# Gated cross-attention followed by a gated top-2 mixture-of-experts feed-forward layer

A Trainium2 kernel in raw Bass, and a series of changes to it. Each change is traced through the code, then its result is given.

The kernel first walks 32 batch entries in chunks of four: TensorE projects, scores and routes, while ScalarE, VectorE and gpsimd normalise, rotate, take the softmax and choose two experts per token. Each token's row is scattered by gpsimd into `slots_dram`, grouped by expert, and the attention result is stored to `out` as the base. A second phase runs 72 tiles of 128 rows through rings of `R = 8` buffers: SP loads `xs`, TensorE multiplies by the expert weights, VectorE and ScalarE form `hh` and `ys`, and gpsimd scatters `ys` into `out` with an accumulating DMA. Explicit semaphores order the engines; `sent[r]` counts the landed scatters of ring slot `r`, starting from 16 that a small DMA of `pad_sb` contributes. The table `order` tells `send` whether a tile starts a new expert and must therefore wait for the tile just before it.

## The inputs

The reference program's inputs, by name, type and shape:

~~~text
x: float32 [32, 128, 128]
ctx_1024: float32 [32, 128, 128]
g_xattn: float32 [1]
g_ffn: float32 [1]
L0_xattn_Wq_w: float32 [128, 128]
L0_xattn_Wq_b: float32 [128]
L0_xattn_Wk_w: float32 [128, 128]
L0_xattn_Wk_b: float32 [128]
L0_xattn_Wv_w: float32 [128, 128]
L0_xattn_Wv_b: float32 [128]
L0_xattn_Wo_w: float32 [128, 128]
L0_xattn_Wo_b: float32 [128]
L0_ffn_norm_scale: float32 [128]
L0_ffn_w_router: float32 [8, 128]
L0_ffn_w_up: float32 [8, 704, 128]
L0_ffn_w_down: float32 [8, 128, 352]
~~~

## The kernel

This version passes the check below. Parts that the changes do not touch are left out, as marked.

~~~python
import concourse.bass as bass
import numpy as np
from concourse import mybir
from contextlib import ExitStack
F32 = mybir.dt.float32
BF16 = mybir.dt.bfloat16
U32 = mybir.dt.uint32
I32 = mybir.dt.int32
ALU = mybir.AluOpType
ACT = mybir.ActivationFunctionType
AX = mybir.AxisListType
B, S, D = 32, 128, 128
NH, DK = 16, 8
NI = NH // 2
E, H = 8, 352
CH = 4
NCH = B // CH
CT = CH * S
COMBO_Q = (0, 0, 0, 1, 1, 2)
COMBO_K = (0, 1, 2, 0, 1, 0)
SLOT = 8
NMAX = 2
ROWS = DK * SLOT - NMAX
STACKED = 16 * 2 * len(COMBO_Q)
HC = -(-H // 128)
EW = 2 * H + HC * D
CAP = B * S + 128
TRASH = E * CAP
TILE_BITS = (TRASH // 128).bit_length()
SLOTS = 128 * 2 ** TILE_BITS
R = 8
NT = -(-(2 * B * S + E * 127) // 128)
NT += -NT % R
RW = 132
NCA = 3 * 128
WARM1, WARM2 = 24, 12
PAD_ROW = B * S
SCORE_SCALE = float(1.0 / np.sqrt(np.float32(DK)))
def counts(value):
    return not isinstance(value, int) or value > 0
def apart(eng, sem):
    eng.sem_inc(sem, 1)
class Chain:
    def __init__(self, eng, sem, base):
        self.eng, self.sem, self.base, self.n = eng, sem, base, 0
    def link(self, ins):
        self.n += 1
        ins.then_inc(self.sem, 1)
        self.eng.wait_ge(self.sem, self.base + self.n)
def flamingo(nc, x, ctx_in, gates, consts, wqk, bqk, wv, bvb, wo, bob, nscale, wr, wup, wdn, tokrow, out):
    ctx = ExitStack()
    with ctx:
        def sb(name, shape, dt=F32):
            return ctx.enter_context(nc.sbuf_tensor(name, shape, dt))
        def sem(name):
            return ctx.enter_context(nc.semaphore(name))
        slots_dram = nc.dram_tensor("slots_dram", [SLOTS, RW], F32, kind="Internal").ap()
# ... lines 58 to 63 left out
        tile_no, place8 = con[0:E, 706:706 + NT], con[0:1, 706 + NT:706 + 2 * NT]
        order16 = con[0:1, 706 + 2 * NT:706 + 3 * NT]
        conb = sb("conb", [128, 3, 128], BF16)
        identb, upperb, onesb = conb[:, 0, :], conb[:, 1, :], conb[:, 2, :]
# ... lines 68 to 102 left out
        xr = sb("xr", [128, 2, CH, 2, RW])
        nTs = sb("nTs", [128, CT])
        sc, top = sb("sc", [128, CH, E]), sb("top", [128, CH, E])
        idx = sb("idx", [128, CH, E], U32)
        sub, ee = sb("sub", [128, CH, E]), sb("ee", [128, CH, E])
        m12 = sb("m12", [128, 2, CH, E])
        mb = sb("mb", [128, CH, E], BF16)
        carry = sb("carry", [128, E], BF16)
        cs = sb("cs", [128, E])
        tp, tm = sb("tp", [128, CH, E]), sb("tm", [128, 2, CH, E])
        slf = sb("slf", [128, 2, CH])
        slu = sb("slu", [128, 2, CH, 2], U32)
        sume, rsum = sb("sume", [128, CH]), sb("rsum", [128, CH])
        wf_sb = sb("wf_sb", [128, E * EW])
        cnt_i, nt_i = sb("cnt_i", [E, 1], I32), sb("nt_i", [E, 1], I32)
        ntf, tsf, tef, tc = (sb(n, [E, 1]) for n in ("ntf", "tsf", "tef", "tc"))
        s1, sel = sb("s1", [E, NT]), sb("sel", [E, NT])
        tabv = sb("tabv", [E, 3, NT])
        order = sb("order", [1, NT], I32)
        rows2 = sb("rows2", [1, NT // 2], I32)
        word = sb("word", [1, NT // 4], I32)
        shifted, odd = sb("shifted", [1, NT // 4 + 1, 4]), sb("odd", [1, NT // 2])
        w4, w3 = sb("w4", [1, NT // 4]), sb("w3", [1, NT // 4])
        padrow = sb("padrow", [1, E], I32)
        pad_sb = sb("pad_sb", [128, RW])
        xs = sb("xs", [128, R, RW])
        xT = sb("xT", [128, 2, 128])
        sg, hh = sb("sg", [128, 2, H]), sb("hh", [128, 2, H])
        hT = sb("hT", [128, 2, HC * 128])
        ys = sb("ys", [128, R, D])
        yi, yc = sb("yi", [128, R], U32), sb("yc", [128, R])
        bank = [ctx.enter_context(nc.psum_tensor(f"bank{i}", [128, 512], F32)) for i in range(8)]
        SB, STB, PVB, SMALL, HB, PR = bank[0:2], bank[2:4], bank[4], bank[5], bank[6], bank[7]
        PB = PR
        heads_ps = HB[:, :].rearrange("p (h d) -> p h d", h=NH)
        mT_ps = SMALL[0:NH, 256:384]
        NW0, NW1, NW2 = 3, 2, 5
# ... lines 140 to 165 left out
        tile_in = [sem(f"tile_in{r}") for r in range(R)]
        sent = [sem(f"sent{r}") for r in range(R)]
        f_x, f_up, f_hT, f_y = map(sem, ("f_x", "f_up", "f_hT", "f_y"))
        fa_x, fa_g, fa_y, fd_i, fd_h, fd_hT = map(sem, ("fa_x", "fa_g", "fa_y", "fd_i", "fd_h", "fd_hT"))
        d_rows = sem("d_rows")
        def tile_after(q, r, k):
            return q + (r + k) // R, (r + k) % R
        def is_tile(q, r):
            return not isinstance(q, int) or R * q + r < NT
        def there(n):
            return 0 <= n < NCH
        def real(b):
            return 0 <= b < B
        block = ctx.enter_context(nc.Block())
        @block.sync
        def _(sp):
            def load_x(n):
                sp.dma_start(x_sb[:, CH * n:CH * (n + 1), :], x[CH * n:CH * (n + 1), :, :].rearrange("b s d -> s b d"))\
                    .then_inc(x_in[n % 4], 16)
            def load_ctx(n):
                if n >= 2:
                    sp.wait_ge(pe_cT, n - 1)
                sp.dma_start(ctx_sb[:, n % 2, :, :], ctx_in[CH * n:CH * (n + 1), :, :].rearrange("b s d -> s b d"))\
                    .then_inc(ctx_in_[n % 2], 16)
            def stack(n, t, combos):
                for m in combos:
                    sp.dma_start((qs, ks)[t][m:128:SLOT, n % 2, :, :], parts[:, t, (COMBO_Q, COMBO_K)[t][m], :])\
                        .then_inc(stack_in[n % 2], 16)
            def stack_free(n):
                if n >= 2:
                    sp.wait_ge(pe_st, 16 * (n - 1))
            def stack_q_high(n):
                sp.wait_ge(a_hq, n + 1)
                stack(n, 0, (0, 1, 2))
            def stack_q_low(n):
                sp.wait_ge(a_mq, n + 1)
                stack(n, 0, (3, 4))
                sp.wait_ge(p_lq, n + 1)
                stack(n, 0, (5,))
            def stack_k_high(n):
                sp.wait_ge(a_hk, n + 1)
                stack(n, 1, (0, 3, 5))
            def stack_k_low(n):
                sp.wait_ge(a_mk, n + 1)
                stack(n, 1, (1, 4))
                sp.wait_ge(p_lk, n + 1)
                stack(n, 1, (2,))
# ... lines 213 to 219 left out
            def store(c):
                sp.wait_ge(a_base, c + 1)
                sp.dma_start(out[CH * c:CH * (c + 1), :, :].rearrange("b s d -> s b d"), x_sb[:, CH * c:CH * (c + 1), :])\
                    .then_inc(out_sem, 16)
# ... lines 224 to 271 left out
            for e in range(E // 2):
                row = sp.value_load(padrow[0:1, e:e + 1], min_val=0, max_val=TRASH - 128)
                sp.dma_start(slots_dram[bass.ds(row, 128), :], pad_sb[:, :]).then_inc(padded[0], 16)
            sp.wait_ge(d_tab, 1)
            def body(q):
                for r in range(R):
                    t = R * q + r
                    if r % 2 == 0:
                        pair = sp.value_load(rows2[0:1, bass.ds(R // 2 * q + r // 2, 1)], min_val=0, max_val=4 ** TILE_BITS - 1)
                    if isinstance(q, int) and q == 0 and r == 0:
                        sp.wait_ge(padded[0], 16 * (E // 2))
                        sp.wait_ge(padded[1], 16 * (E - E // 2))
                        sp.wait_ge(scattered[0], 16 + 128 * (NCH // 2))
                        sp.wait_ge(scattered[1], 16 + 128 * (NCH // 2))
                    row = ((pair >> (TILE_BITS * (r % 2))) & (2 ** TILE_BITS - 1)) * 128
                    if counts(t - R + 1):
                        sp.wait_ge(f_x, t - R + 1)
                    if counts(t - R + 1):
                        sp.wait_ge(fd_i, t - R + 1)
                    apart(sp, s_apart)
                    sp.dma_start(xs[:, r, :], slots_dram[bass.ds(row, 128), :]).then_inc(tile_in[r], 16)
            body(0)
            with sp.Fori(1, NT // R) as q:
                body(q)
            for r in range(R):
                sp.wait_ge(sent[r], 16 * (NT // R + 1))
        @block.gpsimd
        def _(pool):
            def power(n):
                pool.wait_ge(d_ve, n + 1)
                if n:
                    pool.wait_ge(a_xh, n)
                nc.gpsimd.tensor_tensor(rs[:, :], ve[:, :], mhalf[:, 0, :], ALU.pow).then_inc(p_rs, 1)
            def rotate_k(n):
                pool.wait_ge(a_cT, n + 1)
                if n:
                    pool.wait_ge(pe_k, n)
                for dst, tab in ((ka, cosT), (kb, sinT)):
                    last = nc.gpsimd.tensor_tensor(dst[:, :].rearrange("p (k s) -> p k s", k=CH),
                                                   cTs[:, :].rearrange("p (k s) -> p k s", k=CH),
                                                   tab.unsqueeze(1).to_broadcast([128, CH, S]), ALU.mult)
                last.then_inc(p_k, 1)
            def low(n, t):
                pool.wait_ge((a_mq, a_mk)[t], n + 1)
                nc.gpsimd.tensor_tensor(parts[:, t, 2, :], r1[:, t, :], parts[:, t, 1, :], ALU.subtract)\
                    .then_inc((p_lq, p_lk)[t], 1)
            def power2(c):
                pool.wait_ge(d_ve2, c + 1)
                nc.gpsimd.tensor_tensor(rs2[:, c % 2, :, :], ve2[:, :, :], mhalf[:, :, :], ALU.pow).then_inc(p_rs2, 1)
            def slots_ready(c):
                pool.wait_ge(d_slot, c + 1)
                pool.wait_ge(a_xn, c + 1)
                if c == NCH - 1:
                    pool.wait_ge(d_rows, 1)
                pool.wait_ge(d_cg, c + 1)
                apart(pool, p_apart)
            def scatter(c, k, kk):
                if k == 0 and kk == 0:
                    slots_ready(c)
                nc.gpsimd.indirect_dma_start(
                    out=slots_dram, out_offset=bass.IndirectOffsetOnAxis(ap=slu[:, c % 2, k, kk:kk + 1], axis=0),
                    in_=xr[:, c % 2, k, kk, :], in_offset=None).then_inc(scattered[c % 2], 16)
            def scatter_between(b, c, k):
                for kk in range(2):
                    pool.wait_ge(a_exp, 4 * b + 2 + 2 * kk)
                    scatter(c, k, kk)
            def scatter_rest(c, first):
                for k in range(first, CH):
                    for kk in range(2):
                        scatter(c, k, kk)
            pool.dma_start(tok_sb[:, :, :], tokrow).then_inc(scattered[1], 16)
            nc.gpsimd.memset(mhalf[:, :, :], -0.5).then_inc(zeroed, 1)
            pool.wait_ge(zeroed, 1)
            nc.gpsimd.memset(ks[:, 0, :, :].bitcast(U32), 0x3F803F80).then_inc(zeroed, 1)
            pool.wait_ge(zeroed, 2)
            power(0)
            nc.gpsimd.memset(pad_sb[:, :], 0.0).then_inc(zeroed, 1)
            pool.wait_ge(zeroed, 3)
            nc.gpsimd.memset(pad_sb[:, D:D + 1].bitcast(U32), PAD_ROW).then_inc(zeroed, 1)
            pool.wait_ge(zeroed, 4)
            pool.wait_ge(c_in, 16 * NW0)
            rotate_k(0)
            power(1)
            low(0, 0)
            low(0, 1)
            rotate_k(1)
            power(2)
            nc.gpsimd.memset(qs[:, 1, :, :].bitcast(U32), 0).then_inc(zeroed, 1)
            nc.gpsimd.memset(ks[:, 1, :, :].bitcast(U32), 0x3F803F80).then_inc(zeroed, 1)
            pool.dma_start(slots_dram[TRASH:TRASH + 128, :], pad_sb[:, :]).then_inc(scattered[0], 16)
            for r in range(R):
                pool.dma_start(slots_dram[TRASH + 128 + r:TRASH + 129 + r, :], pad_sb[0:1, :]).then_inc(sent[r], 16)
            low(1, 0)
            for b in range(B):
                c, u = b // CH, b % CH
                if u == 0:
                    if there(c + 1):
                        low(c + 1, 1)
                    if there(c - 3):
                        scatter_between(b, c - 3, 3)
                if u == 1:
                    if there(c - 1):
                        power2(c - 1)
                    if there(c - 2):
                        scatter_between(b, c - 2, 0)
                if u == 2:
                    if there(c + 2):
                        rotate_k(c + 2)
                    if there(c - 2):
                        scatter_between(b, c - 2, 1)
                if u == 3:
                    if there(c - 2):
                        scatter_between(b, c - 2, 2)
                    if there(c + 2):
                        low(c + 2, 0)
                    if there(c + 3):
                        power(c + 3)
            scatter_rest(NCH - 3, 3)
            power2(NCH - 1)
            scatter_rest(NCH - 2, 0)
            scatter_rest(NCH - 1, 0)
            def send(q):
                for r in range(R):
                    t = R * q + r
                    if counts(t):
                        landed = pool.value_load(order[0:1, bass.ds(t, 1)], min_val=16, max_val=16 * (NT // R + 1))
                        pool.wait_ge(sent[(r - 1) % R], landed)
                    if r >= 2 or counts(q):
                        pool.wait_ge(sent[(r - 2) % R], 16 * (q + (r - 2) // R + 2))
                    pool.wait_ge(fa_y, t + 1)
                    apart(pool, p_apart)
                    nc.gpsimd.indirect_dma_start(
                        out=out.rearrange("b s d -> (b s) d"), out_offset=bass.IndirectOffsetOnAxis(ap=yi[:, r:r + 1], axis=0),
                        in_=ys[:, r, :], in_offset=None, bounds_check=PAD_ROW - 1, oob_is_err=False, compute_op=ALU.add)\
                        .then_inc(sent[r], 16)
            for r in range(R):
                pool.wait_ge(sent[r], 16)
            pool.wait_ge(out_sem, 16 * NCH)
            pool.wait_ge(d_tab, 1)
            send(0)
            with pool.Fori(1, NT // R) as q:
                send(q)
        @block.scalar
        def _(act):
            def normalise(n):
                act.wait_ge(d_rs, n + 1)
                if n:
                    act.wait_ge(pe_xT, n)
                for k in range(CH):
                    last = nc.scalar.activation(xh[:, k, :], x_sb[:, CH * n + k, :], ACT.Identity,
                                                bias=nmr[:, k:k + 1], scale=rs[:, k:k + 1])
                last.then_inc(a_xh, 1)
            def transposed_x(n, ps):
                act.wait_ge(pe_xT, n + 1)
                if n:
                    act.wait_ge(d_q, n)
                nc.scalar.activation(xTs[:, :], ps[:, :], ACT.Copy).then_inc(a_xT, 1)
            def transposed_ctx(n, ps):
                act.wait_ge(pe_cT, n + 1)
                if n:
                    act.wait_ge(p_k, n)
                    act.wait_ge(pe_v, n)
                nc.scalar.activation(cTs[:, :], ps[:, :], ACT.Copy).then_inc(a_cT, 1)
            def high(n, t, ps):
                if n:
                    act.wait_ge(stack_in[(n - 1) % 2], STACKED * ((n - 1) // 2 + 1))
                act.wait_ge((pe_q, pe_k)[t], n + 1)
                nc.scalar.activation(parts[:, t, 0, :], ps[:, :], ACT.Identity, bias=bqk_sb[:, t:t + 1])\
                    .then_inc((a_hq, a_hk)[t], 1)
            def middle(n, t):
                act.wait_ge((d_rq, d_rk)[t], n + 1)
                nc.scalar.activation(parts[:, t, 1, :], r1[:, t, :], ACT.Copy).then_inc((a_mq, a_mk)[t], 1)
            def values(n, ps):
                act.wait_ge(pe_v, n + 1)
                if n >= 2:
                    act.wait_ge(pe_pv, 16 * (n - 1))
                nc.scalar.activation(v9[:, n % 2, :, :, 0:DK], ps[:, :].rearrange("p (k h d) -> p k h d", k=CH, h=NH),
                                     ACT.Copy).then_inc(a_v, 1)
# ... lines 450 to 455 left out
            def heads_out(b):
                act.wait_ge(pe_pv, 4 * b + 4)
                if b:
                    act.wait_ge(pe_heads, b)
                nc.scalar.activation(oT[:, :, :].rearrange("p g s -> p (g s)"), PVB[:, :], ACT.Copy).then_inc(a_oT, 1)
            def attended(b):
                act.wait_ge(pe_aT, b + 1)
                if b:
                    act.wait_ge(pe_o, b)
                nc.scalar.activation(onT[:, :], SMALL[:, 0:D], ACT.Copy).then_inc(a_aT, 1)
# ... lines 466 to 481 left out
            def rows_transposed(c):
                act.wait_ge(pe_nT, c + 1)
                if c:
                    act.wait_ge(pe_r, c)
                nc.scalar.activation(nTs[:, :], PR[:, :], ACT.Identity, scale=ns_sb[:, 0:1]).then_inc(a_nT, 1)
            def expert_exp(c):
                act.wait_ge(d_top, c + 1)
                nc.scalar.activation(ee[:, :, :], sub[:, :, :], ACT.Exp).then_inc(a_e, 1)
            def stack_k_first(combos):
                for m in combos:
                    act.dma_start(ks[m:128:SLOT, 0, :, :], parts[:, 1, COMBO_K[m], :]).then_inc(stack_in[0], 16)
# ... lines 493 to 561 left out
            for e in range(E // 2, E):
                row = act.value_load(padrow[0:1, e:e + 1], min_val=0, max_val=TRASH - 128)
                act.dma_start(slots_dram[bass.ds(row, 128), :], pad_sb[:, :]).then_inc(padded[1], 16)
            def rows_up(q, r):
                t = R * q + r
                act.wait_ge(f_x, t + 1)
                if counts(2 * (t - 1)):
                    act.wait_ge(f_up, 2 * (t - 1))
                nc.scalar.activation(xT[:, r % 2, :], bank[4][:, 0:128], ACT.Identity, scale=ns_sb[:, 0:1])\
                    .then_inc(fa_x, 1)
            def gate(q, r):
                t = R * q + r
                act.wait_ge(f_up, 2 * t + 1)
                if counts(t - 1):
                    act.wait_ge(fd_h, t - 1)
                nc.scalar.activation(sg[:, r % 2, :], bank[2 * (r % 2)][:, 0:H], ACT.Silu).then_inc(fa_g, 1)
            def result(q, r):
                t = R * q + r
                act.wait_ge(f_y, t + 1)
                if counts(q):
                    act.wait_ge(sent[r], 16 * (q + 1))
                act.wait_ge(fd_i, t + 1)
                nc.scalar.activation(ys[:, r, :], bank[6 + r % 2][:, 0:D], ACT.Identity, scale=yc[:, r:r + 1]).then_inc(fa_y, 1)
            for r in range(3):
                rows_up(0, r)
                if r:
                    gate(0, r - 1)
            def body(q):
                for r in range(R):
                    if is_tile(*tile_after(q, r, 3)):
                        rows_up(*tile_after(q, r, 3))
                    if is_tile(*tile_after(q, r, 2)):
                        gate(*tile_after(q, r, 2))
                    result(q, r)
            body(0)
            with act.Fori(1, NT // R - 1) as q:
                body(q)
            body(NT // R - 1)
        @block.vector
        def _(dve):
            def bias_parts():
                ch = Chain(dve, d_bo, 0)
                ch.link(nc.vector.tensor_tensor(bop[:, 0, :], SMALL[0:3, 0:D], bo_sb[:, :], ALU.add))
                ch.link(nc.vector.tensor_copy(bhigh[:, 0, :], bop[:, 0, :]))
                ch.link(nc.vector.tensor_tensor(bop[:, 1, :], bop[:, 0, :], bhigh[:, 0, :], ALU.subtract))
                ch.link(nc.vector.tensor_copy(bhigh[:, 1, :], bop[:, 1, :]))
                ch.link(nc.vector.tensor_tensor(bhigh[:, 2, :], bop[:, 1, :], bhigh[:, 1, :], ALU.subtract))
                ch.link(nc.vector.tensor_scalar(bop[:, 0, :], bhigh[:, 0, :], ident[0:3, 0:1], None, ALU.mult))
                ch.link(nc.vector.scalar_tensor_tensor(bop[:, 1, :], bhigh[:, 1, :], ident[0:3, 1:2], bop[:, 0, :],
                                                       ALU.mult, ALU.add))
                nc.vector.scalar_tensor_tensor(bop3[:, :], bhigh[:, 2, :], ident[0:3, 2:3], bop[:, 1, :], ALU.mult, ALU.add)\
                    .then_inc(d_bo, 1)
            def statistics(n):
                dve.wait_ge(x_in[n % 4], 16 * (n // 4 + 1))
                for k in range(CH):
                    last = nc.vector.bn_stats(st6[:, k, :], x_sb[:, CH * n + k, :])
                last.then_inc(d_stat, 1)
            def variance(n):
                dve.wait_ge(d_stat, 2 * n + 1)
                for k in range(CH):
                    last = nc.vector.bn_aggr(mv[:, k, :], st6[:, k, :])
                last.then_inc(d_stat, 1)
            def widen(n):
                dve.wait_ge(d_stat, 2 * n + 2)
                nc.vector.tensor_scalar(ve[:, :], mv[:, :, 1], 1e-5, None, ALU.add).then_inc(d_ve, 1)
            def shift(n):
                dve.wait_ge(p_rs, n + 1)
                nc.vector.scalar_tensor_tensor(nmr[:, :], mv[:, :, 0], -1.0, rs[:, :], ALU.mult, ALU.mult)\
                    .then_inc(d_rs, 1)
            def rotate_q(n):
# ... lines 632 to 634 left out
                for dst, tab in ((qa, cosT), (qb, sinT)):
                    last = nc.vector.tensor_tensor(dst[:, :].rearrange("p (k s) -> p k s", k=CH),
                                                   xTs[:, :].rearrange("p (k s) -> p k s", k=CH),
                                                   tab.unsqueeze(1).to_broadcast([128, CH, S]), ALU.mult)
                last.then_inc(d_q, 1)
            def remainder(n, t, ps):
# ... lines 641 to 643 left out
                nc.vector.scalar_tensor_tensor(r1[:, t, :], ps[:, :], bqk_sb[:, t:t + 1], parts[:, t, 0, :],
                                               ALU.add, ALU.subtract).then_inc((d_rq, d_rk)[t], 1)
            def maximum(b, g):
                dve.wait_ge(pe_s, 4 * b + g + 1)
                if g == 0 and b >= 2:
                    dve.wait_ge(pe_mT, b - 1)
                at = (g % 2) * NI + 4 * (g // 2)
                nc.vector.tensor_reduce(nmx[:, b % 2, at:at + 4], SB[g % 2][:, :].rearrange("p (h s) -> p h s", h=4),
                                        AX.X, ALU.max, negate=True).then_inc(d_max, 1)
            def maximum_high(b):
                dve.wait_ge(pe_mT, b + 1)
                if b >= 2:
                    dve.wait_ge(m_in[b % 2], 32 * (b // 2))
                nc.vector.tensor_copy(mTs[:, b % 2, 0, :], mT_ps).then_inc(d_mh, 1)
            def maximum_low(b):
                dve.wait_ge(d_mh, b + 1)
                nc.vector.tensor_tensor(mTs[:, b % 2, 1, :], mT_ps, mTs[:, b % 2, 0, :], ALU.subtract).then_inc(d_mT, 1)
            def sums(b):
                dve.wait_ge(pe_heads, b + 1)
                nc.vector.reciprocal(rc[:, :], heads_ps[:, :, DK]).then_inc(d_rc, 1)
            def divide(b):
# ... lines 665 to 667 left out
                nc.vector.tensor_tensor(on[:, :].rearrange("p (h d) -> p h d", h=NH), heads_ps[:, :, 0:DK],
                                        rc[:, :].unsqueeze(2).to_broadcast([128, NH, DK]), ALU.mult).then_inc(d_on, 1)
            def add_attention(b):
                dve.wait_ge(pe_o, b + 1)
                dve.wait_ge(a_xh, b // CH + 1)
                nc.vector.scalar_tensor_tensor(x_sb[:, b, :], SMALL[:, D:2 * D], tg[:, 0:1], x_sb[:, b, :],
                                               ALU.mult, ALU.add).then_inc(d_x1, 1)
            def statistics1(b):
                dve.wait_ge(d_x1, b + 1)
                nc.vector.bn_stats(st6b[:, b % CH, :], x_sb[:, b, :]).then_inc(d_bn, 1)
            def statistics2(c):
# ... lines 679 to 683 left out
                nc.vector.tensor_scalar(ve2[:, 0, :], mv2[:, :, 1], 1e-5, None, ALU.add)
                nc.vector.tensor_scalar(ve2[:, 1, :], mv2[:, :, 1], 1.0 + 1e-6, 1e-11, ALU.mult, ALU.add).then_inc(d_ve2, 1)
            def scales2(c):
                if c:
# ... lines 688 to 692 left out
                nc.vector.scalar_tensor_tensor(fbias[:, CH * c:CH * c + CH], mv2[:, :, 0], ntg[:, 0:1], rs2[:, c % 2, 0, :],
                                               ALU.mult, ALU.mult).then_inc(d_fs, 1)
            def last_rows():
                dve.wait_ge(d_sc2, NCH)
# ... lines 697 to 701 left out
            def take_scores(c):
                dve.wait_ge(pe_r, c + 1)
                if c:
                    dve.wait_ge(a_e, c)
                nc.vector.tensor_copy(sc[:, :, :], HB[:, 0:CH * E].rearrange("p (k e) -> p k e", k=CH)).then_inc(d_sc, 1)
            def choose_values(c):
                dve.wait_ge(d_sc, c + 1)
                for k in range(CH):
                    last = nc.vector.max(top[:, k, :], sc[:, k, :])
                last.then_inc(d_mx, 1)
# ... lines 712 to 717 left out
            def choose_masks(c):
                dve.wait_ge(d_top, c + 1)
                nc.vector.tensor_tensor(m12[:, :, :, :], iota4.unsqueeze(1).to_broadcast([128, 2, CH, E]),
                                        idx[:, :, 0:2].rearrange("p k a -> p a k").unsqueeze(3).to_broadcast([128, 2, CH, E]),
                                        ALU.is_equal).then_inc(d_m12, 1)
            def choose_sum(c):
                if c:
                    dve.wait_ge(pe_pos, c)
                dve.wait_ge(d_m12, c + 1)
                nc.vector.tensor_tensor(mb[:, :, :], m12[:, 0, :, :], m12[:, 1, :, :], ALU.add).then_inc(d_mb, 1)
            def take_positions(c):
                dve.wait_ge(pe_pos, c + 1)
                nc.vector.tensor_tensor(tp[:, :, :], HB[:, 64:64 + CH * E].rearrange("p (k e) -> p k e", k=CH), ebase4,
                                        ALU.add).then_inc(d_tp, 1)
            def place_rows(c):
                dve.wait_ge(d_tp, c + 1)
                nc.vector.tensor_tensor(tm[:, :, :, :], tp[:, :, :].unsqueeze(1).to_broadcast([128, 2, CH, E]),
                                        m12[:, :, :, :], ALU.mult)
                nc.vector.tensor_reduce(cs[:, :], mb[:, :, :].rearrange("p k e -> p e k"), AX.X, ALU.add).then_inc(d_sl, 1)
                dve.wait_ge(scattered[c % 2], 16 + 128 * (c // 2))
                nc.vector.tensor_copy(xr[:, c % 2, :, :, D:D + 1].bitcast(U32), tok_sb[:, CH * c:CH * c + CH, :].unsqueeze(3))
            def place(c):
                dve.wait_ge(d_sl, c + 1)
                nc.vector.tensor_tensor(carry[:, :], carry[:, :], cs[:, :], ALU.add)
                nc.vector.tensor_reduce(slf[:, :, :], tm[:, :, :, :], AX.X, ALU.add).then_inc(d_slf, 1)
            def place_numbers(c):
                dve.wait_ge(d_slf, c + 1)
                nc.vector.tensor_copy(slu[:, c % 2, :, :], slf[:, :, :].rearrange("p a k -> p k a")).then_inc(d_slot, 1)
            def probabilities(c, step):
                if step == 0:
                    dve.wait_ge(a_e, c + 1)
                    nc.vector.tensor_reduce(sume[:, :], ee[:, :, :], AX.X, ALU.add).then_inc(d_pr, 1)
                if step == 1:
                    dve.wait_ge(d_pr, 2 * c + 1)
# ... lines 752 to 780 left out
            dve.wait_ge(a_tg, 1)
            nc.vector.tensor_scalar(ntg[:, :], tg[:, 1:2], -1.0, None, ALU.mult).then_inc(d_ntg, 1)
            rotate_q(1)
            statistics(2)
# ... lines 785 to 801 left out
            for b in range(B + 2 * CH):
# ... lines 803 to 833 left out
                if real(b + 2):
                    maximum(b + 2, 2)
                if u == 0 and there(c - 2):
                    choose_masks(c - 2)
# ... lines 838 to 847 left out
                if real(b + 2):
                    maximum(b + 2, 3)
                if u == 3 and there(c + 3):
                    widen(c + 3)
# ... lines 852 to 864 left out
            dve.wait_ge(pe_cnt, 1)
            ch.link(nc.vector.tensor_scalar(cnt_i[:, :], PB[0:E, 0:1], 127.0, None, ALU.add))
            ch.link(nc.vector.tensor_scalar(nt_i[:, :], cnt_i[:, :], 7, None, ALU.arith_shift_right))
            nc.vector.tensor_tensor(padrow[:, :], PB[0:1, 8:8 + E], ebase4[0:1, 0, :], ALU.add)
            nc.vector.tensor_copy(ntf[:, :], nt_i[:, :]).then_inc(d_nt, 1)
            dve.wait_ge(pe_ts, 1)
            ch.link(nc.vector.tensor_copy(tsf[:, :], PB[0:E, 16:17]))
            nc.vector.scalar_tensor_tensor(tc[:, :], tsf[:, :], -1.0, exp_tile, ALU.mult, ALU.add)
            ch.link(nc.vector.tensor_tensor(tef[:, :], tsf[:, :], ntf[:, :], ALU.add))
            ch.link(nc.vector.tensor_scalar(s1[:, :], tile_no, tsf[:, 0:1], None, ALU.is_ge))
            ch.link(nc.vector.scalar_tensor_tensor(sel[:, :], tile_no, tef[:, 0:1], s1[:, :], ALU.is_lt, ALU.mult))
            nc.vector.scalar_tensor_tensor(tabv[:, 0, :], tile_no, tc[:, 0:1], sel[:, :], ALU.add, ALU.mult)
            nc.vector.tensor_scalar(tabv[:, 1, :], sel[:, :], exp_no, None, ALU.mult)
            nc.vector.scalar_tensor_tensor(tabv[:, 2, :], tile_no, tsf[:, 0:1], sel[:, :], ALU.is_equal, ALU.mult).then_inc(d_ts, 1)
            dve.wait_ge(pe_tab, 1)
            pairs = PB[0:1, 32:32 + NT].rearrange("p (n two) -> p n two", two=2)
            ch.link(nc.vector.tensor_scalar(odd[:, :], pairs[:, :, 1], float(TRASH // 128), float(2 ** TILE_BITS), ALU.add, ALU.mult))
            nc.vector.scalar_tensor_tensor(rows2[:, :], pairs[:, :, 0], float(TRASH // 128), odd[:, :], ALU.add, ALU.add)
            ch.link(nc.vector.tensor_tensor(shifted[:, 0:NT // 4, :].rearrange("p q r -> p (q r)"), PB[0:1, 32 + NT:32 + 2 * NT],
                                            place8, ALU.mult))
            nc.vector.scalar_tensor_tensor(order[:, :], PB[0:1, 32 + 2 * NT:32 + 3 * NT], 16.0, order16, ALU.mult, ALU.add)
            nc.vector.tensor_reduce(w4[:, :], shifted[:, 0:NT // 4, :], AX.X, ALU.add)
            ch.link(nc.vector.tensor_reduce(w3[:, :], shifted[:, 1:NT // 4 + 1, 0:3], AX.X, ALU.add))
            nc.vector.scalar_tensor_tensor(word[:, :], w3[:, :], float(8 ** 4), w4[:, :], ALU.mult, ALU.add).then_inc(d_tab, 1)
            def result_rows(q, r):
                t = R * q + r
                dve.wait_ge(tile_in[r], 16 * (q + 1))
                if counts(q):
                    dve.wait_ge(sent[r], 16 * (q + 1))
                nc.vector.tensor_copy(yi[:, r:r + 1], xs[:, r, D:D + 1].bitcast(U32))
                nc.vector.tensor_copy(yc[:, r:r + 1], xs[:, r, D + 1:D + 2]).then_inc(fd_i, 1)
            def hidden(q, r):
                t = R * q + r
                dve.wait_ge(fa_g, t + 1)
                dve.wait_ge(f_up, 2 * t + 2)
                if counts(t - 1):
                    dve.wait_ge(f_hT, t - 1)
                nc.vector.tensor_tensor(hh[:, r % 2, :], sg[:, r % 2, :], bank[2 * (r % 2) + 1][:, 0:H], ALU.mult)\
                    .then_inc(fd_h, 1)
            def hidden_down(q, r):
                t = R * q + r
                dve.wait_ge(f_hT, t + 1)
                if counts(t - 1):
                    dve.wait_ge(f_y, t - 1)
                nfull = H // 128 * 128
                nc.vector.tensor_copy(hT[:, r % 2, 0:nfull], bank[5][:, 0:nfull])
                nc.vector.tensor_copy(hT[0:H - nfull, r % 2, nfull:nfull + 128], bank[5][0:H - nfull, nfull:nfull + 128])\
                    .then_inc(fd_hT, 1)
# ... lines 913 to 917 left out
            def body(q):
                for r in range(R):
                    if is_tile(*tile_after(q, r, 2)):
                        hidden(*tile_after(q, r, 2))
                    if is_tile(*tile_after(q, r, 3)):
                        result_rows(*tile_after(q, r, 3))
                    if is_tile(*tile_after(q, r, 1)):
                        hidden_down(*tile_after(q, r, 1))
# ... lines 926 to 930 left out
        def _(pe):
            mm = nc.tensor.matmul
            def keep_warm(ps, n):
                for _ in range(n):
                    mm(ps[:, :], warm[:, 0:128], warm[:, :], start=True, stop=True)
# ... lines 936 to 1017 left out
            def transpose_maximum(b):
                pe.wait_ge(d_max, 4 * b + 4)
                if b >= 3:
                    pe.wait_ge(d_x1, b - 2)
                nc.tensor.transpose(mT_ps, nmx[:, b % 2, :], ident).then_inc(pe_mT, 1)
            def transpose_attended(b):
                pe.wait_ge(d_on, b + 1)
                pe.wait_ge(d_mT, min(b + 3, B))
                nc.tensor.transpose(SMALL[:, 0:D], on[:, :], ident).then_inc(pe_aT, 1)
            def project_out(b):
                pe.wait_ge(a_aT, b + 1)
                mm(SMALL[:, D:2 * D], onT[:, :], wo_sb[:, :], start=True, stop=False)
                mm(SMALL[:, D:2 * D], onesb[0:3, :], bop3[:, :], start=False, stop=True).then_inc(pe_o, 1)
# ... lines 1031 to 1134 left out
            mm(PB[0:E, 0:1], carry[:, :], onesb[:, 0:1], start=True, stop=True)
            mm(PB[0:1, 8:8 + E], onesb[:, 0:1], carry[:, :], start=True, stop=True).then_inc(pe_cnt, 1)
            pe.wait_ge(d_nt, 1)
            mm(PB[0:E, 16:17], upper[0:E, 0:E], ntf[:, :], start=True, stop=True).then_inc(pe_ts, 1)
            pe.wait_ge(d_ts, 1)
            mm(PB[0:1, 32:32 + 3 * NT], ones[0:E, 0:1], tabv[:, :, :].rearrange("p a t -> p (a t)"), start=True, stop=True)\
# ... lines 1141 to 1143 left out
            def experts_from(n):
                w = pe.value_load(word[0:1, bass.ds(n, 1)], min_val=0, max_val=8 ** 7 - 1)
                return [((w >> (3 * r)) & 7) * EW for r in range(7)]
# ... lines 1147 to 1152 left out
            def up(q, r, w):
# ... lines 1154 to 1157 left out
                mm(bank[2 * (r % 2)][:, 0:H], xT[:, r % 2, :], wf_sb[:, bass.ds(w + H, H)], start=True, stop=True)\
                    .then_inc(f_up, 1)
                mm(bank[2 * (r % 2) + 1][:, 0:H], xT[:, r % 2, :], wf_sb[:, bass.ds(w, H)], start=True, stop=True)\
                    .then_inc(f_up, 1)
            def transpose_hidden(q, r):
                t = R * q + r
                pe.wait_ge(fd_h, t + 1)
                if counts(t):
                    pe.wait_ge(fd_hT, t)
                for n in range(HC):
# ... lines 1168 to 1170 left out
            def down(q, r, w):
                t = R * q + r
                pe.wait_ge(fd_hT, t + 1)
                if counts(t - 1):
                    pe.wait_ge(fa_y, t - 1)
                for n in range(HC):
                    wide = min(128, H - 128 * n)
                    last = mm(bank[6 + r % 2][:, 0:D], hT[0:wide, r % 2, 128 * n:128 * n + 128],
                              wf_sb[0:wide, bass.ds(w + 2 * H + n * D, D)], start=(n == 0), stop=(n == HC - 1))
                last.then_inc(f_y, 1)
            first = experts_from(0)
# ... lines 1182 to 1188 left out
            def body(q):
                w = experts_from(2 * q)
                for r in range(R):
                    if r == 4:
                        w = experts_from(2 * q + 1)
                    down(q, r, w[r % 4])
                    if is_tile(*tile_after(q, r, 1)):
                        transpose_hidden(*tile_after(q, r, 1))
                    if is_tile(*tile_after(q, r, 4)):
                        transpose_tile(*tile_after(q, r, 4))
                    if is_tile(*tile_after(q, r, 3)):
                        up(*tile_after(q, r, 3), w[r % 4 + 3])
# ... lines 1201 to 1204 left out
def lay_out(inp):
    f = np.float32
    half = D // 2
    a = {k: np.asarray(v) for k, v in inp.items()}
    def stacked(w):
        return w.reshape(NI, 2, DK, -1).transpose(1, 2, 0, 3).reshape(NH * DK, -1)
    wq, wk = stacked(a["L0_xattn_Wq_w"]), stacked(a["L0_xattn_Wk_w"])
    wqk = np.stack([wq.T, np.roll(wq, half, axis=1).T, wk.T, np.roll(wk, half, axis=1).T], axis=1)
    bqk = np.concatenate([stacked(a["L0_xattn_Wq_b"]), stacked(a["L0_xattn_Wk_b"])], axis=1)
    pos = np.arange(1, S + 1, dtype=f)[:, None]
    theta = f(10000.0) ** (f(-2.0) * np.arange(half, dtype=f) / f(D))
    angle = pos * theta.astype(f)
    cos = np.repeat(np.cos(angle), 2, axis=1).T.astype(f)
    sin = np.repeat(np.sin(angle), 2, axis=1).T.astype(f)
    sin = np.concatenate([sin[half:], -sin[:half]])
    grid = np.arange(128)
    con = np.concatenate([
        np.eye(128, dtype=f), cos, sin, (grid[:, None] < grid[None, :]).astype(f), np.ones((128, 128), f),
        np.broadcast_to(np.tile(np.arange(E, dtype=f), CH), (128, CH * E)),
        np.broadcast_to(np.tile(np.arange(E, dtype=f) * f(CAP), CH), (128, CH * E)),
        grid[:, None].astype(f), ((grid[:, None] * CAP - TRASH) // 128).astype(f),
        np.broadcast_to(np.arange(NT, dtype=f), (128, NT)),
        np.broadcast_to(f(8) ** (np.arange(NT) % 4).astype(f), (128, NT)),
        np.broadcast_to((16 * (1 + np.maximum(np.arange(NT) - 1, 0) // R)).astype(f), (128, NT))], axis=1)
    tok = np.repeat((np.arange(B)[None, :] * S + grid[:, None])[:, :, None], 2, axis=2)
    r = np.broadcast_to
    order = np.array([2 * (4 * (g // 2) + k) + g % 2 for g in range(4) for k in range(4)])
    order = (order[:, None] * DK + np.arange(DK)[None, :]).reshape(-1)
    return dict(
        x=a["x"], ctx_in=a["ctx_1024"],
        gates=r(np.concatenate([a["g_xattn"], a["g_ffn"]])[None, :], (128, 2)), consts=con, wqk=wqk, bqk=bqk,
        wv=a["L0_xattn_Wv_w"].T[:, order], bvb=np.repeat(a["L0_xattn_Wv_b"][order][:, None], 3, axis=1),
        wo=a["L0_xattn_Wo_w"].T[order], bob=np.repeat(a["L0_xattn_Wo_b"][None, :], 3, axis=0),
        nscale=a["L0_ffn_norm_scale"][:, None], wr=a["L0_ffn_w_router"].T,
        wup=a["L0_ffn_w_up"].transpose(2, 0, 1).reshape(D, E * 2 * H),
        wdn=a["L0_ffn_w_down"].transpose(2, 0, 1).reshape(H, E * D),
        tokrow=tok.astype(np.uint32))
def kernel(**inputs):
    import concourse.bacc as bacc
    from concourse.bass_utils import run_bass_kernel_spmd
    nc = bacc.Bacc("TRN2", target_bir_lowering=False, num_devices=1)
    arrays, args = {}, {}
    for name, value in lay_out(inputs).items():
        value = np.ascontiguousarray(value)
        arrays[f"in_{name}"] = value
        args[name] = nc.dram_tensor(f"in_{name}", value.shape, mybir.dt.from_np(value.dtype), kind="ExternalInput").ap()
    args["out"] = nc.dram_tensor("out_0", (B, S, D), F32, kind="ExternalOutput").ap()
# ... lines 1252 to 1255 left out
~~~

## The check

Each version is built for the chip and then run in the instruction-level simulator with its race detector on. The run must end, and the outputs must be finite and agree with the reference within bounds. A version can fail by a data race (a PSUM bank conflict among them), a semaphore race, a deadlock, NaN or inf, wrong values, a read of memory that it has not written, or a refusal by the build. The simulator fills memory that was never written with NaN and refuses most reads of bytes that still belong to an earlier tile.

## Change 1, to the kernel above

~~~diff
--- before.py
+++ after.py
@@ -294,7 +294,7 @@
             with sp.Fori(1, NT // R) as q:
                 body(q)
             for r in range(R):
-                sp.wait_ge(sent[r], 16 * (NT // R + 1))
+                sp.wait_ge(sent[r], 16 * (NT // R))
         @block.gpsimd
         def _(pool):
             def power(n):
@@ -359,8 +359,6 @@
             nc.gpsimd.memset(qs[:, 1, :, :].bitcast(U32), 0).then_inc(zeroed, 1)
             nc.gpsimd.memset(ks[:, 1, :, :].bitcast(U32), 0x3F803F80).then_inc(zeroed, 1)
             pool.dma_start(slots_dram[TRASH:TRASH + 128, :], pad_sb[:, :]).then_inc(scattered[0], 16)
-            for r in range(R):
-                pool.dma_start(slots_dram[TRASH + 128 + r:TRASH + 129 + r, :], pad_sb[0:1, :]).then_inc(sent[r], 16)
             low(1, 0)
             for b in range(B):
                 c, u = b // CH, b % CH
~~~

The change removes the eight small DMAs from `pad_sb` that incremented each `sent[r]` before the expert phase, and lowers the final `sent[r]` wait on the sync queue by 16. Two things are to be checked: whether every wait on `sent[r]` ahead of and inside `send` can be met by increments that remain, and whether the thresholds in `result` and `result_rows` match the new counts.

With the `pad_sb` DMAs gone, the only `.then_inc(sent[r], 16)` left is on the scatter inside `send`, on the gpsimd queue. That queue still executes `pool.wait_ge(sent[r], 16)` for every `r` ahead of `send(0)`. At `r` = 0 the count is 0 against 16, and every increment stands behind the wait on the same queue, so gpsimd waits on itself.

The final SP wait of 144 fits nine scatters, but `result` and `result_rows` still ask for `16 * (q + 1)` where q scatters give 16 * q. This is a second fault; the gpsimd wait comes first, because it withholds even scatter 0. VectorE's `body(0)` at `r` = 5 calls `result_rows(1, 0)` and finds `sent[0]` at 0 against 32. It never reaches `hidden_down(0, 6)`, so `fd_hT` stays at 6 while `down(0, 6)` needs 7. `f_y` then stays at 6 while ScalarE's `result(0, 6)` needs 7, and SP stops with `fd_i` at 8 against 9. No queue can move: a deadlock.

Verdict: it deadlocks.

Result: the version deadlocked.

~~~text
DeadlockException: Deadlock detected!
simulate(): machine quiescent with 7 timeline(s) still parked — deadlock:
  Core 0: PL waits for an instruction of its own.
  The program has branches, so an instruction said to be still to come may never run.
  Core 0: PL is stuck at I-1122 (EventSemaphore, just after kernel.py:331): sent0 (Sem211) is 0 and must be >= 16. PL I-1130 (DMACopy, kernel.py:401) would add 16, but comes 7 instructions after this wait, on the same engine; 1 more instruction would add to it.
  Core 0: ACT is stuck at I-2495 (EventSemaphore, just before kernel.py:582): f_y (Sem222) is 6 and must be >= 7. PE I-7981 (Matmult, kernel.py:1176) would add 1, but comes 8 instructions after I-7954, where PE is stuck; 17 more instructions would add to it.
[cut]
~~~

## Change 2, to the kernel above

~~~diff
--- before.py
+++ after.py
@@ -404,8 +404,6 @@
                         out=out.rearrange("b s d -> (b s) d"), out_offset=bass.IndirectOffsetOnAxis(ap=yi[:, r:r + 1], axis=0),
                         in_=ys[:, r, :], in_offset=None, bounds_check=PAD_ROW - 1, oob_is_err=False, compute_op=ALU.add)\
                         .then_inc(sent[r], 16)
-            for r in range(R):
-                pool.wait_ge(sent[r], 16)
             pool.wait_ge(out_sem, 16 * NCH)
             pool.wait_ge(d_tab, 1)
             send(0)
@@ -578,8 +576,8 @@
             def result(q, r):
                 t = R * q + r
                 act.wait_ge(f_y, t + 1)
-                if counts(q):
-                    act.wait_ge(sent[r], 16 * (q + 1))
+                if counts(16 * q):
+                    act.wait_ge(sent[r], 16 * q)
                 act.wait_ge(fd_i, t + 1)
                 nc.scalar.activation(ys[:, r, :], bank[6 + r % 2][:, 0:D], ACT.Identity, scale=yc[:, r:r + 1]).then_inc(fa_y, 1)
             for r in range(3):
~~~

The change drops the gpsimd queue's wait for 16 on each `sent[r]` before `send(0)`, and lowers the `sent[r]` threshold in `result` by 16. Two things are to be checked: whether the earlier scatter from `ys[:, r, :]` has landed before `result` rewrites it, and whether each `sent` threshold in `send` still implies the intended scatter landed when the `pad_sb` DMAs are not awaited there.

For `q` ≥ 1, `result` writes `ys[:, r, :]` only after `act.wait_ge(fd_i, t + 1)`. `result_rows` raises `fd_i` once per tile, in tile order, behind `dve.wait_ge(sent[r], 16 * (q + 1))`. By then `sent[r]` has been given 16 by its `pad_sb` DMA and 16 by each of q scatters; the next scatter needs `fa_y` from this very `result`. The threshold is the whole count issued, so the earlier scatter from the slot has landed, and `fd_i` carries that to ScalarE.

In `send`, `16 * (q + (r - 2) // R + 2)` is likewise the pad plus every scatter issued on that slot, as is `landed` where an expert starts. The pads precede the row scatters on the gpsimd queue, and SP loads no tile before `scattered` holds 528 twice. The Trainium skill's "DMA: Bandwidth & Descriptors" states that all 16 engines post a gpsimd DMA's increments, each after that engine's earlier writes. The pads are therefore counted before `fa_y` admits any scatter.

Verdict: it passes the check.

Result: the version passed the check.

## Change 3, on top of change 2

~~~diff
--- before.py
+++ after.py
@@ -118,7 +118,7 @@
         ntf, tsf, tef, tc = (sb(n, [E, 1]) for n in ("ntf", "tsf", "tef", "tc"))
         s1, sel = sb("s1", [E, NT]), sb("sel", [E, NT])
         tabv = sb("tabv", [E, 3, NT])
-        order = sb("order", [1, NT], I32)
+        orderf, order = sb("orderf", [1, NT]), sb("order", [1, NT], I32)
         rows2 = sb("rows2", [1, NT // 2], I32)
         word = sb("word", [1, NT // 4], I32)
         shifted, odd = sb("shifted", [1, NT // 4 + 1, 4]), sb("odd", [1, NT // 2])
@@ -294,7 +294,7 @@
             with sp.Fori(1, NT // R) as q:
                 body(q)
             for r in range(R):
-                sp.wait_ge(sent[r], 16 * (NT // R + 1))
+                sp.wait_ge(sent[r], 16 * (NT // R))
         @block.gpsimd
         def _(pool):
             def power(n):
@@ -359,8 +359,6 @@
             nc.gpsimd.memset(qs[:, 1, :, :].bitcast(U32), 0).then_inc(zeroed, 1)
             nc.gpsimd.memset(ks[:, 1, :, :].bitcast(U32), 0x3F803F80).then_inc(zeroed, 1)
             pool.dma_start(slots_dram[TRASH:TRASH + 128, :], pad_sb[:, :]).then_inc(scattered[0], 16)
-            for r in range(R):
-                pool.dma_start(slots_dram[TRASH + 128 + r:TRASH + 129 + r, :], pad_sb[0:1, :]).then_inc(sent[r], 16)
             low(1, 0)
             for b in range(B):
                 c, u = b // CH, b % CH
@@ -394,10 +392,10 @@
                 for r in range(R):
                     t = R * q + r
                     if counts(t):
-                        landed = pool.value_load(order[0:1, bass.ds(t, 1)], min_val=16, max_val=16 * (NT // R + 1))
+                        landed = pool.value_load(order[0:1, bass.ds(t, 1)], min_val=1, max_val=16 * (NT // R))
                         pool.wait_ge(sent[(r - 1) % R], landed)
                     if r >= 2 or counts(q):
-                        pool.wait_ge(sent[(r - 2) % R], 16 * (q + (r - 2) // R + 2))
+                        pool.wait_ge(sent[(r - 2) % R], 16 * (q + (r - 2) // R + 1))
                     pool.wait_ge(fa_y, t + 1)
                     apart(pool, p_apart)
                     nc.gpsimd.indirect_dma_start(
@@ -880,15 +878,16 @@
             nc.vector.scalar_tensor_tensor(rows2[:, :], pairs[:, :, 0], float(TRASH // 128), odd[:, :], ALU.add, ALU.add)
             ch.link(nc.vector.tensor_tensor(shifted[:, 0:NT // 4, :].rearrange("p q r -> p (q r)"), PB[0:1, 32 + NT:32 + 2 * NT],
                                             place8, ALU.mult))
-            nc.vector.scalar_tensor_tensor(order[:, :], PB[0:1, 32 + 2 * NT:32 + 3 * NT], 16.0, order16, ALU.mult, ALU.add)
+            nc.vector.scalar_tensor_tensor(orderf[:, :], PB[0:1, 32 + 2 * NT:32 + 3 * NT], 16.0, order16, ALU.mult, ALU.add)
             nc.vector.tensor_reduce(w4[:, :], shifted[:, 0:NT // 4, :], AX.X, ALU.add)
             ch.link(nc.vector.tensor_reduce(w3[:, :], shifted[:, 1:NT // 4 + 1, 0:3], AX.X, ALU.add))
+            nc.vector.tensor_scalar(order[:, :], orderf[:, :], 1.0, None, ALU.max)
             nc.vector.scalar_tensor_tensor(word[:, :], w3[:, :], float(8 ** 4), w4[:, :], ALU.mult, ALU.add).then_inc(d_tab, 1)
             def result_rows(q, r):
                 t = R * q + r
                 dve.wait_ge(tile_in[r], 16 * (q + 1))
-                if counts(q):
-                    dve.wait_ge(sent[r], 16 * (q + 1))
+                if counts(16 * q):
+                    dve.wait_ge(sent[r], 16 * q)
                 nc.vector.tensor_copy(yi[:, r:r + 1], xs[:, r, D:D + 1].bitcast(U32))
                 nc.vector.tensor_copy(yc[:, r:r + 1], xs[:, r, D + 1:D + 2]).then_inc(fd_i, 1)
             def hidden(q, r):
@@ -1223,7 +1222,7 @@
         grid[:, None].astype(f), ((grid[:, None] * CAP - TRASH) // 128).astype(f),
         np.broadcast_to(np.arange(NT, dtype=f), (128, NT)),
         np.broadcast_to(f(8) ** (np.arange(NT) % 4).astype(f), (128, NT)),
-        np.broadcast_to((16 * (1 + np.maximum(np.arange(NT) - 1, 0) // R)).astype(f), (128, NT))], axis=1)
+        np.broadcast_to((16 * np.maximum((np.arange(NT) - 1) // R, 0)).astype(f), (128, NT))], axis=1)
     tok = np.repeat((np.arange(B)[None, :] * S + grid[:, None])[:, :, None], 2, axis=2)
     r = np.broadcast_to
     order = np.array([2 * (4 * (g // 2) + k) + g % 2 for g in range(4) for k in range(4)])
~~~

The change removes the initial DMAs on `sent[r]`, lowers the remaining thresholds and the `order16` constants by 16, and builds `order` from a new `orderf` clamped to at least 1. Two things are to be checked: whether `orderf` is complete before the clamp reads it and `order` before `send` loads it, and whether every `sent` wait is reachable and implies the scatter it guards has landed.

`orderf` is written two VectorE instructions ahead of the `ch.link` on `w3`, whose wait holds the queue until `w3` is complete; the clamp follows. `order` precedes `word`, which raises `d_tab`, and gpsimd waits for `d_tab` before `send(0)`. VectorE works in order, so both tables are complete when read.

Each `sent[r]` now receives 9 × 16 = 144, which the final SP wait matches. `result` and `result_rows` ask for 16 per earlier scatter, and the wait two tiles back asks for all issued on that slot. For tiles 1 to 8 `order16` is 0, and 16 is added only where an expert starts. One of at most eight starts is tile 0, so some tile there gets 0, clamped to 1. Where tile 1 continues tile 0's expert, gpsimd issues the scatter that takes `sent[0]` from 0 to 16, one per DMA engine, then waits for 1. One engine's increment passes that wait with fifteen outstanding: a semaphore race. A chip would not be harmed, since tiles of one expert hold different tokens.

Verdict: it fails with a semaphore race.

Result: the version failed with a semaphore race.

~~~text
SemaphoreRace: Pool (I-1134) waits for semaphore $211 sent0 >= 1, which can be met part-way through Pool (I-1122) (incremented it to 16): on hardware the wait may pass before all of it has landed.
~~~
